# A change to a kernel

A Trainium2 kernel in raw Bass. Each change is traced through the code before it is run; then its result is given, and at the end why.

## The inputs

From the reference program:

~~~python
kernel_name = 'mk_flamingo_gated_d1_seqx_r4_ce8df3'
~~~

The reference program's inputs, by name, type and shape:

~~~text
x: float32 [4, 512, 512]
ctx_1024: float32 [4, 512, 256]
g_xattn: float32 [1]
g_ffn: float32 [1]
L0_xattn_in_proj_w: float32 [512, 256]
L0_xattn_conv_w: float32 [512, 4]
L0_xattn_conv_b: float32 [512]
L0_xattn_x_proj_w: float32 [48, 512]
L0_xattn_dt_proj_w: float32 [512, 16]
L0_xattn_dt_proj_b: float32 [512]
L0_xattn_A_log: float32 [512, 16]
L0_xattn_D: float32 [512]
L0_ffn_gate_w: float32 [16, 512]
L0_ffn_w13: float32 [16, 704, 512]
L0_ffn_w2: float32 [16, 512, 352]
L0_ffn_sw13: float32 [1408, 512]
L0_ffn_sw2: float32 [512, 704]
~~~

## The kernel

This version passes the check below. Parts that the changes do not touch are left out, as marked.

~~~python
from contextlib import ExitStack
import concourse.bass as bass
from concourse import mybir
F32 = mybir.dt.float32
F32R = mybir.dt.float32r
I32 = mybir.dt.int32
U32 = mybir.dt.uint32
ALU = mybir.AluOpType
ACT = mybir.ActivationFunctionType
AX = mybir.AxisListType
P = 128
NB, L, H = 4, 512, 512
DM, DI, DS, DR, DC = 256, 512, 16, 16, 4
J = DI // P
TC = L // P
KC = DM // P
E, TOPK, I = 16, 6, 352
# ... lines 18 to 25 left out
TT = TOKENS // P
# ... lines 27 to 31 left out
HALF = TT // 2
# ... lines 33 to 40 left out
PE_LEAD = {0: [("inproj", "pre", 0), ("inproj", "pre", 1), ("inproj", "pre", 2), ("inproj", "pre", 3), ("xproj", "pre", 0), ("xproj2", "pre", 0), ("inproj", "next", 0), ("dt", "pre", 0), ("dt", "pre", 1), ("dt", "pre", 2), ("dt", "pre", 3), ("bt", "pre", 0), ("dut", "pre", 0), ("dut", "pre", 1), ("dut", "pre", 2), ("dut", "pre", 3)]}
PE_FIRST = {0: [("inproj", "pre", 1)], 1: [("inproj", "pre", 2)], 2: [("inproj", "pre", 3)], 4: [("xproj", "pre", 0), ("xproj2", "pre", 0)],
            5: [("dt", "pre", 0)], 6: [("dt", "pre", 1), ("dt", "pre", 2)], 7: [("dt", "pre", 3)], 8: [("bt", "pre", 0)],
            9: [("inproj", "next", 0), ("inproj", "next", 1)], 10: [("inproj", "next", 2)], 11: [("inproj", "next", 3)], 12: [("dut", "pre", 0)],
            13: [("dut", "pre", 1)], 14: [("szt", "own", 0), ("dut", "pre", 2), ("szt", "own", 1), ("szt", "own", 2)],
            15: [("dut", "pre", 3), ("szt", "own", 3)]}
PE_SECOND = {0: [("xproj", "pre", 0), ("xproj2", "pre", 0)], 2: [("dt", "pre", 0), ("dt", "pre", 1)], 3: [("dt", "pre", 2)],
             5: [("dt", "pre", 3), ("bt", "pre", 0)], 7: [("inproj", "next", 0)],
             8: [("xlt", "epi", 0), ("inproj", "next", 1), ("xlt", "epi", 1), ("inproj", "next", 2)], 9: [("xlt", "epi", 2)],
             10: [("inproj", "next", 3), ("xlt", "epi", 3)], 11: [("gate", "epi", 0), ("dut", "pre", 0)], 12: [("gate2", "epi", 0)],
             13: [("dut", "pre", 1), ("szt", "own", 0)], 14: [("dut", "pre", 2), ("szt", "own", 1)],
             15: [("szt", "own", 2), ("dut", "pre", 3), ("szt", "own", 3)]}
PE_THIRD = {0: [("xproj", "pre", 0), ("xproj2", "pre", 0)], 1: [("dt", "pre", 0), ("dt", "pre", 1)], 3: [("dt", "pre", 2)], 5: [("dt", "pre", 3)],
            8: [("bt", "pre", 0), ("xlt", "epi", 0)],
            9: [("xlt", "epi", 1), ("xlt", "epi", 2), ("xlt", "epi", 3), ("gate", "epi", 0), ("dut", "pre", 0), ("gate2", "epi", 0)],
            12: [("dut", "pre", 1), ("szt", "own", 0), ("dut", "pre", 2), ("szt", "own", 1)], 13: [("szt", "own", 2), ("dut", "pre", 3)],
# ... lines 57 to 98 stand in the diff
            15: [("gate", "end", 1), ("match", "last", 0), ("gate", "end", 2), ("match", "last", 1)]}
POOL_LEAD = {0: [("delta", "pre", 0), ("delta", "pre", 1), ("delta", "pre", 2), ("du", "pre", 0), ("du", "pre", 1), ("delta", "pre", 3), ("du", "pre", 2), ("du", "pre", 3)]}
POOL_FIRST = {6: [("delta", "pre", 0)], 8: [("delta", "pre", 1), ("du", "pre", 0)], 11: [("delta", "pre", 2), ("du", "pre", 1), ("du", "pre", 2)],
              13: [("delta", "pre", 3)], 14: [("du", "pre", 3)]}
POOL_SECOND = {0: [("x2", "epi", 0), ("x2", "epi", 1)], 2: [("x2", "epi", 2)], 5: [("x2", "epi", 3)], 6: [("delta", "pre", 0), ("delta", "pre", 1)],
               7: [("delta", "pre", 2), ("delta", "pre", 3), ("du", "pre", 0)], 11: [("du", "pre", 1)], 12: [("du", "pre", 2)],
               14: [("du", "pre", 3)]}
POOL_THIRD = {0: [("x2", "epi", 0), ("x2", "epi", 1)], 1: [("x2", "epi", 2)], 2: [("x2", "epi", 3), ("delta", "pre", 0)], 5: [("delta", "pre", 1)],
              7: [("delta", "pre", 2)], 8: [("du", "pre", 0)], 9: [("delta", "pre", 3), ("du", "pre", 1)], 11: [("du", "pre", 2)],
              12: [("du", "pre", 3)]}
POOL_LAST = {2: [("x2", "epi", 0), ("x2", "epi", 1), ("x2", "epi", 2), ("x2", "epi", 3)]}
SP_LEAD = {0: [("load", "next", 0), ("xrow", "pre", 0), ("xproj", "pre", 0)]}
SP_FIRST = {0: [("load", "next", 0)], 6: [("xrow", "pre", 0)], 7: [("xproj", "pre", 0)]}
SP_SECOND = {0: [("load", "next", 0)], 2: [("xproj", "pre", 0)], 3: [("x2", "epi", 0)], 7: [("rows", "epi", 0), ("xrow", "pre", 0)]}
SP_THIRD = {2: [("xproj", "pre", 0)], 3: [("x2", "epi", 0)], 7: [("rows", "epi", 0), ("xrow", "pre", 0)], 12: [("weights", "late", 0)]}
SP_LAST = {3: [("x2", "epi", 0)], 6: [("rows", "epi", 0)], 9: [("weights", "late", 0)], 15: [("weights", "end", 0)]}
# ... lines 115 to 117 left out
ACT_WORK = by_run(ACT_LEAD, ACT_FIRST, ACT_SECOND, ACT_THIRD, ACT_LAST)
DVE_WORK = by_run(DVE_LEAD, DVE_FIRST, DVE_SECOND, DVE_THIRD, DVE_LAST)
POOL_WORK = by_run(POOL_LEAD, POOL_FIRST, POOL_SECOND, POOL_THIRD, POOL_LAST)
SP_WORK = by_run(SP_LEAD, SP_FIRST, SP_SECOND, SP_THIRD, SP_LAST)
def batch_steps(work, b):
    out = []
    for n in range(DS):
        if b >= 0:
            out.append(("step", b, n))
        for kind, whose, i in work[b].get(n, ()):
            q = {"pre": b + 1, "next": b + 2, "epi": b - 1, "late": b - 2, "end": b - 1, "last": b, "own": b, "both": b}[whose]
# ... lines 129 to 131 left out
def bank_order():
    out = {}
    for b in range(-1, NB):
        for kind, q, i in batch_steps(PE_WORK, b):
            if kind not in ("step", "gate2", "xproj2"):
# ... lines 137 to 140 left out
def use(kind, i, q):
    return ORDER[kind, i, q] % 2, ORDER[kind, i, q] // 2
def stage_a(eng, work, handlers, between=None):
    def run(b):
        for kind, q, i in batch_steps(work, b):
            if kind in handlers:
                handlers[kind](q, i)
    run(-1)
    if between:
        between()
    for b in range(NB):
        run(b)
def mamba_moe(nc, x, ctxT, g_x, g_f, inT, convw, convb, xpT, dtwT, dtb, alog, dvec,
# ... lines 154 to 156 left out
    c_d = nc.dram_tensor("c_rows", (NB, DS, L), F32, kind="Internal").ap()
# ... lines 158 to 161 left out
    with ExitStack() as ctx:
        def alloc(stack, name, shape, dt=F32):
            return stack.enter_context(nc.sbuf_tensor(name, shape, dt))
        def sem(name):
            return ctx.enter_context(nc.semaphore(name))
        banks = [ctx.enter_context(nc.psum_tensor(f"bank{i}", [P, 512], F32)) for i in range(8)]
        ysum, dbu, misc = banks[0:4], banks[4:6], banks[6:8]
# ... lines 169 to 181 left out
        rank = alloc(ctx, "rank", [P, E, TT])
# ... lines 183 to 194 left out
        sw = alloc(mem, "sw", [P, J, L])
# ... lines 196 to 214 left out
        delta, duT, u = (delta0, delta1), (duT0, duT1), (u0, u1)
        iota16 = alloc(mem, "iota16", [P, DS])
        cw = alloc(mem, "cw", [P, J, DC])
        cb = alloc(mem, "cb", [P, J])
        dtbias = alloc(mem, "dtbias", [P, J])
        dsk = alloc(mem, "dsk", [P, J])
        aneg = alloc(mem, "aneg", [P, J, DS])
        aexp = alloc(mem, "aexp", [P, J, DS])
# ... lines 223 to 237 left out
        nmr = alloc(mem, "nmr", [P, TC])
# ... lines 239 to 241 left out
        btn = alloc(mem, "btn", [P, TC, DS])
        btc = alloc(mem, "btc", [P, TC, DS])
# ... lines 244 to 293 left out
        xrow_in = sem("xrow_in")
        full = [sem("misc_full0"), sem("misc_full1")]
        gone = [sem("misc_gone0"), sem("misc_gone1")]
        stats_done = sem("stats_done")
        lnv_done = sem("lnv_done")
        lnv2_done = sem("lnv2_done")
        rstd_done = sem("rstd_done")
        nmr_done = sem("nmr_done")
        bst_done = sem("bst_done")
        conv_done = sem("conv_done")
        silu_done = sem("silu_done")
        siluz_done = sem("siluz_done")
# ... lines 306 to 312 stand in the diff
        sw_done = sem("sw_done")
        st_done = sem("st_done")
        delta_done = sem("delta_done")
        du_done = sem("du_done")
        btc_done = sem("btc_done")
        g_done = sem("g_done")
        turned = sem("turned")
        dA_done = sem("dA_done")
        scanned = sem("scanned")
        hc_done = sem("hc_done")
        summed = sem("summed")
        y_done = sem("y_done")
# ... lines 325 to 373 left out
        def at_least(eng, s, v):
            if isinstance(v, int) and v <= 0:
                return
            eng.wait_ge(s, v)
        waited = {e: sem(f"waited_{e}") for e in ("sp", "act", "dve", "pe", "pool")}
        def apart(eng, s, v, who):
            at_least(eng, s, v)
            if not isinstance(v, int):
                eng.sem_inc(waited[who], 1)
# ... lines 383 to 395 left out
        def of_first(stage, j, q):
            return ysum[j] if q == 0 else misc[use(stage, j, q)[0]]
        block = ctx.enter_context(nc.Block())
        @block.sync
        def _(sp):
            lead = [(inw, inT.rearrange("(k p) e -> p k e", p=P)), (cw, convw.rearrange("(j p) c -> p j c", p=P)),
                    (cb, convb.rearrange("(j p) -> p j", p=P))]
            consts = [(xpw, xpT.rearrange("(k p) m -> p k m", p=P)), (dtw, dtwT), (dtbias, dtb.rearrange("(j p) -> p j", p=P)),
# ... lines 404 to 415 left out
            def load(q, _):
                if q == 0:
                    return
                bank, m = use("inproj", 3, q - 1)
                sp.wait_ge(full[bank], m + 1)
# ... lines 421 to 427 left out
            def xproj(q, _):
                bank, m = use("xproj", 0, q)
                apart(sp, gone[bank], m + 1, "sp")
                sp.dma_start(c_d[bass.ds(q, 1)].rearrange("a n t -> (a n) t"), xd[CP:CP + DS, :]).then_inc(cd_stored, 16)
            def c_row(b, n):
                if n == 0:
                    apart(sp, cd_stored, 16 * (b + 1), "sp")
                apart(sp, hc_done, (b * DS + n - 3) * J, "sp")
                src = c_d[bass.ds(b, 1), n, :].rearrange("a t -> (a t)")
                sp.dma_start(crow[:, n % 4, :], src.partition_broadcast(P)).then_inc(crow_in[n % 4], 16)
            def step(b, n):
                if n + 3 < DS:
                    c_row(b, n + 3)
                elif b < NB - 1:
                    c_row(b + 1, n + 3 - DS)
                if b == NB - 1 and n == 2:
                    sp.wait_ge(dA_done, b * DS * J)
                    sp.wait_ge(g_done, b * DS)
                    sp.wait_ge(summed, (b - 1) * DS * J + J * J)
                    fetch(0)
                if b == NB - 1 and n == DS - 1:
                    bank, m = use("szt", 3, b)
                    sp.wait_ge(full[bank], m + 1)
                    for t in range(4):
                        x_load(t)
            def x2(b, _):
# ... lines 454 to 467 left out
            def fetch(e):
                at_least(sp, wl_done, e)
# ... lines 470 to 477 left out
            stage_a(sp, SP_WORK, {"load": load, "xrow": xrow_, "xproj": xproj, "step": step, "x2": x2, "rows": rows, "weights": weights}, first_rows)
            x2(NB - 1, 0)
# ... lines 480 to 494 left out
        def _(act):
# ... lines 496 to 503 left out
            def evacuate(stage, i, q, dst, cols, parts=P):
                bank, m = use(stage, i, q)
                apart(act, full[bank], m + 1, "act")
                nc.scalar.copy(dst, misc[bank][0:parts, 0:cols]).then_inc(gone[bank], 1)
            def rstd_(b, _):
                own = not (isinstance(b, int) and b == NB)
                before = not (isinstance(b, int) and b == 0)
                if own:
                    apart(act, stats_done, b + 1, "act")
                    nc.scalar.activation(lnv[:], bag[:, :, 1], ACT.Ln, bias=eps[:]).then_inc(lnv_done, 1)
                if before:
                    apart(act, bag2_done, b, "act")
                    nc.scalar.activation(lnv2[:], bag2[:, :, 1], ACT.Ln, bias=eps[:]).then_inc(lnv2_done, 1)
                if own:
# ... lines 518 to 522 left out
            def inproj(q, j):
                bank, m = use("inproj", j, q)
                act.wait_ge(full[bank], m + 1)
                if j == 0:
                    at_least(act, summed, (q - 2) * DS * J + J * J if q > 1 else 0)
                nc.scalar.activation(u[q % 2][:, j, :], of_first("inproj", j, q)[:], ACT.Copy, scale=cw[:, j, 3:4]).then_inc(tap_done, 1)
            def silu(q, _):
                for j in range(J):
                    bank, m = use("inproj", j, q)
                    act.wait_ge(gone[bank], m + 1)
                    uj = u[q % 2][:, j, :]
                    nc.scalar.activation(uj, uj, ACT.Silu, bias=cb[:, j:j + 1]).then_inc(silu_done, 1)
            def exp_and_ln(*_):
                act.preload_act_table_set(EXP_AND_LN)
            def siluz(b, _):
                apart(act, nmr_done, b + 1, "act")
                if b > 0:
                    bank, m = use("szt", 3, b - 1)
                    act.wait_ge(full[bank], m + 1)
                for j in range(J):
                    nc.scalar.activation(sz[:, j, :], xrow[:, bass.ds(b % 2, 1), j, :].rearrange("p a t -> p (a t)"),
                                         ACT.Silu, bias=nmr[:, j:j + 1], scale=rstd[:, j:j + 1]).then_inc(siluz_done, 1)
            def xproj(q, _):
                at_least(act, cd_stored, 16 * q)
                if not (isinstance(q, int) and q == 0):
                    bank, m = use("bt", 0, q - 1)
                    act.wait_ge(full[bank], m + 1)
                evacuate("xproj", 0, q, xd[:], L, XP)
                if q == 0:
                    setup()
            def bt(q, _):
                evacuate("bt", 0, q, btn[:].rearrange("p c n -> p (c n)"), TC * DS)
            def decay(q, j):
                bank, m = use("dt", j, q)
# ... lines 557 to 565 stand in the diff
                    at_least(act, xadd_done, TC * (q - 1))
                act.wait_ge(se_done, J * q + j + 1)
                nc.scalar.activation(du[:, j, :], sw[:, j, :], ACT.Ln, bias=one[:]).then_inc(sw_done, 1)
            def norm(b, _):
                act.wait_ge(nmr2_done, b + 1)
                act.wait_ge(rows_stored, 16 * (b + 1))
# ... lines 572 to 582 stand in the diff
                at_least(act, y_done, TC * (b - 1) + t + 1)
                nc.scalar.activation(szT[:, t, :], misc[bank][:], ACT.Copy, scale=tgx[:, 0:1]).then_inc(gone[bank], 1)
                act.sem_inc(szt_done, 1)
            def step(b, n):
                if n == 0:
                    bank, m = use("dut", 3, b)
                    act.wait_ge(gone[bank], m + 1)
                    at_least(act, g_done, DS * b)
                    nc.scalar.copy(btc[:], btn[:]).then_inc(btc_done, 1)
                    apart(act, btc_done, b + 1, "act")
                    bank, m = use("dut", 2, b)
                    apart(act, gone[bank], m + 1, "act")
                    apart(act, delta_done, J * (b + 1), "act")
                apart(act, turned, J * (b * DS + n - 1), "act")
                for t in range(TC - 1):
                    g = nc.scalar.activation(gt[:, n % 2, t, :], duT[b % 2][:, t, :],
                                             ACT.Copy, scale=btc[:, t, n:n + 1])
                g = nc.scalar.activation(bdiag[:, n % 2, :], ident[:], ACT.Copy, scale=btc[:, TC - 1, n:n + 1])
                g.then_inc(g_done, 1)
                if b == 0 and n == 0:
                    act.wait_ge(setup_dve, 2)
                for j in range(J):
                    at_least(act, scanned, (b * DS + n - 2) * J + j + 1)
                    nc.scalar.activation(dA[:, 4 * (n % 2) + j, :], delta[b % 2][:, j, :],
                                         ACT.Exp, scale=aneg[:, j, n:n + 1]).then_inc(dA_done, 1)
                if b == NB - 1 and n == 7:
                    act.wait_ge(delta_done, J * NB)
                    act.wait_ge(summed, (b - 1) * DS * J + J * J)
                    split_high(0, 0)
            def xlt(b, t):
                evacuate("xlt", t, b, xlT[:, t, :, :].rearrange("p k m -> p (k m)"), H)
            def gate(b, _):
                bank, m = use("gate", 0, b)
                act.wait_ge(gone[bank], m + 1)
                nc.scalar.activation(ex[:], lgs[:], ACT.Exp).then_inc(exp_done, 1)
            def split_high(e, t):
                mine = WCOLS if isinstance(e, int) else WCOLS - SHARE
                apart(act, raw_in, 16 * (e + 1), "act")
# ... lines 621 to 627 stand in the diff
                act.dma_start(wraw[:], wall[bass.ds(e, 1)].rearrange("a p c -> p (a c)")).then_inc(raw_in, 16)
            def x_high(t, s):
                act.wait_ge(xt_turned, t + 1)
                at_least(act, up_done, t - 1)
                nc.scalar.copy(xh[:, s, :], banks[4][:]).then_inc(xh_done, 1)
            def gate_up(t, s):
                act.wait_ge(up_done, t + 1)
                at_least(act, am_done, t - 1)
                nc.scalar.activation(sg[:, s, :], banks[2 * s][:, 0:I], ACT.Silu).then_inc(sg_done, 1)
            def a_high(t, s):
                act.wait_ge(am_turned, t + 1)
                at_least(act, down_done, t - 1)
                nc.scalar.copy(ah[:, s, :], banks[5][:, 0:IP]).then_inc(ah_done, 1)
            def y_out(t, slot):
# ... lines 642 to 644 left out
                nc.scalar.copy(ys[:, slot, :], banks[7][:]).then_inc(ys_done, 1)
# ... lines 646 to 649 left out
            def last_xlt(t):
                act.wait_ge(epi_full, t + 1)
                nc.scalar.copy(xlT[:, t, :, :].rearrange("p k m -> p (k m)"), banks[6][:]).then_inc(epi_gone, 1)
# ... lines 653 to 655 left out
            for t in range(1, PEELED):
# ... lines 657 to 666 left out
                if t == 2:
                    norm(NB - 1, 0)
# ... lines 669 to 697 left out
        def _(pool):
            def step(b, n):
                pool.wait_ge(crow_in[n % 4], 16 * (b * (DS // 4) + n // 4 + 1))
                for j in range(J):
                    i = (b * DS + n) * J + j
                    pool.wait_ge(scanned, i + 1)
                    at_least(pool, summed, i - 3)
                    nc.gpsimd.tensor_tensor(hc[:, j, :], hs[:, j, :], crow[:, n % 4, :], ALU.mult).then_inc(hc_done, 1)
                if b == NB - 1 and n >= 8:
                    if n == 8:
                        pool.wait_ge(wh_done, 2)
                        pool.wait_ge(delta_done, J * NB)
                        pool.wait_ge(cd_stored, 16 * NB)
                        pool.wait_ge(summed, b * DS * J + J * J)
                    low_piece(0, n - 8, 8)
            def low_piece(e, k, pieces):
                size, base = WCOLS // pieces, (e % 2) * 2 * WCOLS
                at = k * size
                low = nc.gpsimd.tensor_tensor(w[:, base + WCOLS + at:base + WCOLS + at + size], wraw[:, at:at + size],
                                              w[:, base + at:base + at + size], ALU.subtract)
                if k == pieces - 1:
                    low.then_inc(wl_done, 1)
            def x2_(b, t):
                pool.wait_ge(y_done, TC * b + t + 1)
# ... lines 722 to 728 stand in the diff
                pool.wait_ge(st_done, i + 1)
                nc.gpsimd.tensor_tensor(dj, dj, (st1, st2)[j % 2][:], ALU.subtract).then_inc(raised, 1)
            def du_(q, j):
                i = J * q + j
                pool.wait_ge(delta_done, i + 1)
                pool.wait_ge(silu_done, i + 1)
                nc.gpsimd.tensor_tensor(du[:, j, :], delta[q % 2][:, j, :], u[q % 2][:, j, :], ALU.mult).then_inc(du_done, 1)
            stage_a(pool, POOL_WORK, {"step": step, "x2": x2_, "delta": delta_, "du": du_})
            def split_low(e):
                at = (e % 2) * 2 * WCOLS
                apart(pool, wh_done, 2 * (e + 1), "pool")
                nc.gpsimd.tensor_tensor(columns(w, at + WCOLS, WCOLS), wraw[:], columns(w, at, WCOLS), ALU.subtract).then_inc(wl_done, 1)
# ... lines 741 to 749 left out
            def add(t, s):
# ... lines 751 to 754 left out
                pool.indirect_dma_start(out_rows, bass.IndirectOffsetOnAxis(ap=which, axis=0), ys[:, s, :], None,
                                        bounds_check=TOKENS - 1, oob_is_err=False, compute_op=ALU.add).then_inc(added[s], 16)
# ... lines 757 to 778 left out
            for t in range(NS):
                if t == NS - 3:
                    pool.wait_ge(wts_stored, 16 * NB)
                for late in FIRST_ROWS.get(t, ()):
                    gather(late, late % 4)
# ... lines 784 to 787 left out
                add(t, t % 4)
# ... lines 789 to 795 left out
            with pool.Fori(0, groups - 2) as i:
                for k in range(4):
# ... lines 798 to 801 left out
                    add(t, k)
            rest = tiles_but_12(pool) + 4
            for k in range(8):
# ... lines 805 to 808 left out
                add(rest + k, k % 4)
        @block.vector
        def _(dve):
# ... lines 812 to 826 left out
            def stats(q, _):
# ... lines 828 to 836 left out
            def nmr_(b, _):
                if b > 0:
                    dve.wait_ge(rstd2_done, b)
                    at_least(dve, norm_done, TC * (b - 1))
                    nc.vector.scalar_tensor_tensor(out=nmr2[:], in0=bag2[:, :, 0], scalar=-1.0, in1=rstd2[:],
                                                   op0=ALU.mult, op1=ALU.mult).then_inc(nmr2_done, 1)
                if b < NB:
                    dve.wait_ge(rstd_done, b + 1)
                    nc.vector.scalar_tensor_tensor(out=nmr[:], in0=bag[:, :, 0], scalar=-1.0, in1=rstd[:],
                                                   op0=ALU.mult, op1=ALU.mult).then_inc(nmr_done, 1)
            def inproj(q, j):
                bank, m = use("inproj", j, q)
                dve.wait_ge(tap_done, J * q + j + 1)
                uj = u[q % 2][:, j, :]
                for k in (2, 1, 0):
                    late = 3 - k
                    if late > 1:
                        dve.wait_ge(conv_done, 2 * (J * q + j) + late - 1)
                    nc.vector.scalar_tensor_tensor(out=uj[:, late:L], in0=of_first("inproj", j, q)[:, 0:L - late], scalar=cw[:, j, k:k + 1],
# ... lines 856 to 861 stand in the diff
                at_least(dve, raised, 2 * (i - 1))
                nc.vector.tensor_scalar((st1, st2)[j % 2][:], sw[:, j, :], 1.0, -1.0, ALU.add, ALU.add).then_inc(st_done, 1)
            def delta_(q, j):
                i, dj = J * q + j, delta[q % 2][:, j, :]
                dve.wait_ge(sw_done, i + 1)
                dve.wait_ge(raised, 2 * (i + 1))
                nc.vector.tensor_tensor(dj, dj, du[:, j, :], ALU.add).then_inc(delta_done, 1)
            def step(b, n):
                for j in range(J):
                    i = (b * DS + n) * J + j
                    dve.wait_ge(dA_done, i + 1)
                    dve.wait_ge(turned, i + 1)
                    at_least(dve, hc_done, i - 3)
                    nc.vector.tensor_tensor_scan(hs[:, j, :], dA[:, 4 * (n % 2) + j, :], dbu[j % 2][:], 0.0,
                                                 ALU.mult, ALU.add).then_inc(scanned, 1)
            def y_(b, _):
                if b == NB - 1:
                    bank, m = use("szt", 3, b)
                else:
                    bank, m = use("dut", 3, b + 1)
                dve.wait_ge(full[bank], m + 1)
                bank, m = use("szt", 3, b)
                dve.wait_ge(gone[bank], m + 1)
                dve.wait_ge(summed, (b + 1) * DS * J)
# ... lines 886 to 890 left out
            def stats2(b, _):
# ... lines 892 to 895 left out
            def gate(b, part):
# ... lines 897 to 903 left out
                if part == 0:
                    bank, m = (0, 0) if last else use("gate", 0, b)
                    at = banks[6] if last else misc[bank]
# ... lines 907 to 909 left out
                    else:
                        dve.wait_ge(full[bank], m + 1)
                    chained(nc.vector.tensor_reduce(mx[:], logits, AX.X, ALU.max))
                    nc.vector.tensor_tensor(lgs[:], logits, mx[:].unsqueeze(2).to_broadcast([P, TC, E]),
                                            ALU.subtract).then_inc(epi_gone if last else gone[bank], 1)
# ... lines 915 to 920 left out
                chained(nc.vector.tensor_reduce(sm[:], ex[:], AX.X, ALU.add))
# ... lines 922 to 931 left out
            def gate_late(b, chained):
# ... lines 933 to 936 left out
                chained(nc.vector.tensor_reduce(chosen, eq[:], AX.X, ALU.add))
                chained(nc.vector.tensor_tensor(sc[:], chosen, sc[:], ALU.mult))
                chained(nc.vector.tensor_reduce(s6[:], m8[:, :, 0:TOPK], AX.X, ALU.add))
                chained(nc.vector.tensor_scalar(s6[:], s6[:], 1e-20, None, ALU.add))
                chained(nc.vector.reciprocal(r6[:], s6[:]))
                chained(nc.vector.tensor_scalar(r6g[:], r6[:], tgf[:, 0:1], None, ALU.mult))
                at_least(dve, wts_stored, 16 * b)
# ... lines 944 to 949 left out
            def rank_tokens(part, counts, done, value):
# ... lines 951 to 953 left out
                own, sums = rank[:, :, at:at + HALF], upto[:, :, at:at + HALF]
                if part == 0:
                    chained(nc.vector.memset(rank[:], 0.0))
                chained(nc.vector.tensor_copy(own, total))
                chained(nc.vector.tensor_tensor_scan(upto[:].rearrange("p e c -> p (e c)"), reset[:].rearrange("p e c -> p (e c)"),
                                                     rank[:].rearrange("p e c -> p (e c)"), 0.0, ALU.mult, ALU.add))
                chained(nc.vector.tensor_tensor(place[:], sums, own, ALU.subtract))
                nc.vector.tensor_tensor(ranki[:], place[:], before, ALU.add).then_inc(done, 1)
# ... lines 962 to 964 left out
            def place_tokens():
                chained(nc.vector.tensor_scalar(highi[:], ranki[:], 7, None, ALU.arith_shift_right))
                chained(nc.vector.tensor_scalar(lowi[:], ranki[:], P - 1, None, ALU.bitwise_and))
                chained(nc.vector.scalar_tensor_tensor(out=place[:], in0=lowi[:], scalar=float(NR), in1=highi[:], op0=ALU.mult, op1=ALU.add))
                chained(nc.vector.tensor_tensor(place[:], place[:], first_e[:].unsqueeze(2).to_broadcast([P, E, HALF]), ALU.add))
            def match_choices(q):
                mine = place[:, :, q % 2 * TC:(q % 2 + 1) * TC].rearrange("p e c -> p c e")
                chained(nc.vector.tensor_tensor(eqb[:], choice[:, q * TC:(q + 1) * TC].unsqueeze(3).to_broadcast([P, TC, TOPK, E]),
                                                iotab[:].unsqueeze(1).unsqueeze(1).to_broadcast([P, TC, TOPK, E]), ALU.is_equal))
                chained(nc.vector.tensor_tensor(eqb[:], eqb[:], mine.unsqueeze(2).to_broadcast([P, TC, TOPK, E]), ALU.mult))
                chained(nc.vector.tensor_reduce(posf[:], eqb[:], AX.X, ALU.add))
                nc.vector.tensor_copy(posi[:, q * TC * TOPK:(q + 1) * TC * TOPK].rearrange("p (k c) -> p c k", c=TC),
                                      posf[:]).then_inc(pos_ready, 1)
            def rank_early(b, _):
                bank, m = use("count", 0, b)
                dve.wait_ge(plan_in, 16 * N_PLAN)
                dve.wait_ge(full[bank], m + 1)
                rank_tokens(0, misc[bank], gone[bank], m + 1)
# ... lines 983 to 989 stand in the diff
                chained(nc.vector.tensor_copy(count_e[:], upto[:, :, TT - 1]))
                chained(nc.vector.tensor_tensor(over[:], count_e[:].unsqueeze(2).to_broadcast([P, E, TT]),
                                                steps[:].unsqueeze(1).to_broadcast([P, E, TT]), ALU.is_gt))
                chained(nc.vector.tensor_reduce(tiles_e[:], over[:], AX.X, ALU.add))
                chained(nc.vector.tensor_scalar(tiles_e[:], tiles_e[:], 1.0, None, ALU.max))
                chained(nc.vector.tensor_tensor_scan(end_e[:], one_e[:], tiles_e[:], float(NS), ALU.mult, ALU.add))
                chained(nc.vector.tensor_scalar(lasti[:], end_e[:, E - 1:E], 3.0, None, ALU.add))
                chained(nc.vector.tensor_scalar(fours[:, 0:1], lasti[:], 2, None, ALU.arith_shift_right))
                chained(nc.vector.tensor_scalar(fours[:, 1:2], fours[:, 0:1], 4.0, -12.0, ALU.mult, ALU.add))
                chained(nc.vector.tensor_scalar(fours[:, 0:1], fours[:, 0:1], -float(NS // 4), None, ALU.add))
            def number_experts():
                chained(nc.vector.tensor_tensor(past[:], tileno[:, 0, :].unsqueeze(2).to_broadcast([P, NT, E - 1]),
                                                end_e[:, 0:E - 1].unsqueeze(1).to_broadcast([P, NT, E - 1]), ALU.is_ge))
                chained(nc.vector.tensor_reduce(slot[:], past[:], AX.X, ALU.add))
            def number_tiles():
                chained(nc.vector.tensor_tensor(past[:], past[:], tiles_e[:, 0:E - 1].unsqueeze(1).to_broadcast([P, NT, E - 1]), ALU.mult))
                chained(nc.vector.tensor_reduce(begin[:], past[:], AX.X, ALU.add))
                chained(nc.vector.tensor_tensor(begin[:], tileno[:, 0, :], begin[:], ALU.subtract))
                chained(nc.vector.scalar_tensor_tensor(out=column[:], in0=slot[:], scalar=float(TT), in1=begin[:], op0=ALU.mult, op1=ALU.add))
                chained(nc.vector.tensor_scalar(meta[:, 4, :], column[:], float(-NS), 0.0, ALU.add, ALU.max))
            def fill_table():
                chained(nc.vector.tensor_tensor(slot[:], slot[:], tileno[:, 1, :], ALU.add))
                chained(nc.vector.tensor_scalar(meta[:, 0, :], slot[:], 1.0, None, ALU.add))
# ... lines 1013 to 1020 left out
                nc.vector.scalar_tensor_tensor(out=meta[:, 2, :], in0=slot[:], scalar=1.0, in1=fresh[:],
                                               op0=ALU.add, op1=ALU.mult).then_inc(meta_ready, 1)
            def x_low(t, s):
                dve.wait_ge(xh_done, t + 1)
                at_least(dve, up_done, t - 1)
                nc.vector.tensor_tensor(xl[:, s, :], banks[4][:], xh[:, s, :], ALU.subtract).then_inc(xl_done, 1)
            def take_weight(t, s4, m=None):
# ... lines 1028 to 1032 left out
                at_least(dve, am_done, t - 1)
# ... lines 1034 to 1041 left out
            def multiply(t, s):
                dve.wait_ge(sg_done, t + 1)
                dve.wait_ge(cc_done, t + 1)
                at_least(dve, am_turned, t - 1)
                nc.vector.scalar_tensor_tensor(out=am[:, s, 0:I], in0=sg[:, s, :], scalar=cc[:, s:s + 1],
                                               in1=banks[1 + 2 * s][:, 0:I], op0=ALU.mult, op1=ALU.mult).then_inc(am_done, 1)
            def a_low(t, s):
                dve.wait_ge(ah_done, t + 1)
                at_least(dve, down_done, t - 1)
# ... lines 1051 to 1067 left out
            def tile(t, s4, gathers=False, adds=False, m=None):
# ... lines 1069 to 1071 left out
                if isinstance(t, int) and t < NS:
                    for late in FIRST_ROWS.get(t, ()):
                        gather_ids(late, late % 4)
# ... lines 1075 to 1082 left out
            y_(NB - 1, 0)
# ... lines 1084 to 1088 left out
            stats2(NB - 1, 0)
            dve.wait_ge(pad_done, 1)
            multiply(0, 0)
            for t in range(1, PEELED):
# ... lines 1093 to 1103 left out
                if 6 <= t < 9:
                    gate(NB - 1, t - 6)
# ... lines 1106 to 1139 left out
        def _(pe):
            pe.wait_ge(lead_in, 16 * N_LEAD)
            def claim(stage, i, q, own=False):
                bank, m = use(stage, i, q)
                if not own:
                    at_least(pe, gone[bank], m)
                return misc[bank], full[bank]
            def inproj(q, j):
                pe.wait_ge(ctx_in, 16 * (q + 1))
                _, done = claim("inproj", j, q, q == 0)
                for k in range(KC):
                    mm = nc.tensor.matmul(of_first("inproj", j, q)[:], inw[:, k, j * P:(j + 1) * P], ctxt[:, k, :], start=k == 0, stop=k == KC - 1)
# ... lines 1152 to 1160 left out
            def xproj(q, _):
                bank, _ = claim("xproj", 0, q)
                project(q, bank, range(0, J // 2))
            def xproj2(q, _):
                bank, _ = use("xproj", 0, q)
                project(q, misc[bank], range(J // 2, J)).then_inc(full[bank], 1)
            def dt(q, j):
                if j == 0:
                    xb, xm = use("xproj", 0, q)
                    pe.wait_ge(gone[xb], xm + 1)
                _, done = claim("dt", j, q, q == 0)
                if q == 0:
                    pe.wait_ge(gone[use("inproj", j, 0)[0]], use("inproj", j, 0)[1] + 1)
                nc.tensor.matmul(of_first("dt", j, q)[:], dtw[:, j * P:(j + 1) * P], xd[DTP:DTP + DR, :], start=True, stop=True).then_inc(done, 1)
            def bt(q, _):
                bank, done = claim("bt", 0, q)
                if not (isinstance(q, int) and q == 0):
                    apart(pe, btc_done, q, "pe")
                for t in range(TC):
                    mm = nc.tensor.transpose(bank[:, t * DS:(t + 1) * DS], xd[BP:BP + DS, t * P:(t + 1) * P], ident[BP:BP + DS, BP:BP + DS])
                mm.then_inc(done, 1)
            def dut(q, j):
                pe.wait_ge(du_done, J * q + j + 1)
                bank, done = claim("dut", j, q)
                for t in range(TC):
                    mm = nc.tensor.transpose(bank[:, t * P:(t + 1) * P], du[:, j, t * P:(t + 1) * P], ident[:])
                mm.then_inc(done, 1)
# ... lines 1188 to 1191 left out
            def add_product(b, n, j):
                cols = slice(j * P, (j + 1) * P)
                if n == 0 and j == 0:
                    at_least(pe, y_done, TC * b)
# ... lines 1196 to 1198 left out
                pe.wait_ge(hc_done, (b * DS + n) * J + j + 1)
                for t in range(TC):
                    mm = nc.tensor.matmul(ysum[t][:, cols], hc[:, j, t * P:(t + 1) * P], ident[:], start=n == 0 and j == 0, stop=n == DS - 1,
                                          is_transpose=True, skip_group_check=True)
                mm.then_inc(summed, 1)
            def step(b, n):
                before = (b, n - 1) if n else None if isinstance(b, int) and b == 0 else (b - 1, DS - 1)
                pe.wait_ge(g_done, b * DS + n + 1)
                for j in range(J):
                    at_least(pe, scanned, (b * DS + n) * J + j - 1)
                    for t in range(TC):
                        if t < TC - 1:
                            mm = nc.tensor.transpose(dbu[j % 2][:, t * P:(t + 1) * P], gt[:, n % 2, t, j * P:(j + 1) * P], ident[:])
                        else:
                            mm = nc.tensor.matmul(dbu[j % 2][:, t * P:(t + 1) * P], duT[b % 2][:, t, j * P:(j + 1) * P],
# ... lines 1214 to 1217 left out
            def szt(b, t):
                pe.wait_ge(siluz_done, J * (b + 1))
                bank, done = claim("szt", t, b)
# ... lines 1221 to 1223 left out
            def xlt(b, t):
                pe.wait_ge(norm_done, TC * b + t + 1)
                bank, done = claim("xlt", t, b)
# ... lines 1227 to 1229 left out
            def gate(b, _):
                xb, xm = use("xlt", 3, b)
                pe.wait_ge(gone[xb], xm + 1)
                bank, _ = claim("gate", 0, b)
                gate_tiles(bank, 0)
            def gate2(b, _):
                bank, m = use("gate", 0, b)
                gate_tiles(misc[bank], TC // 2).then_inc(full[bank], 1)
# ... lines 1238 to 1252 left out
            stage_a(pe, PE_WORK, {"xproj2": xproj2, "count": count, "inproj": inproj, "xproj": xproj, "bt": bt, "dt": dt, "dut": dut, "step": step,
                                 "szt": szt, "xlt": xlt, "gate": gate, "gate2": gate2})
            def last_xlt(t):
                pe.wait_ge(norm_done, TC * (NB - 1) + t + 1)
                if t == 0:
                    pe.wait_ge(gone[0], ENDS[0])
# ... lines 1259 to 1270 left out
            def turn_x(t, s, m=None):
                rows_in(pe, t, s, m, "pe")
                if isinstance(t, int) and t == 0:
                    pe.wait_ge(scanned, NB * DS * J - 1)
                at_least(pe, xl_done, t)
# ... lines 1276 to 1278 left out
            def up(t, s, chunks, off):
                gate_bank, up_bank = banks[2 * s], banks[1 + 2 * s]
                if chunks[0] == 0:
                    pe.wait_ge(xl_done, t + 1)
                    at_least(pe, am_done, t - 1)
# ... lines 1284 to 1291 left out
            def turn_a(t, s):
                pe.wait_ge(am_done, t + 1)
                at_least(pe, al_done, t)
# ... lines 1295 to 1297 left out
            def down(t, s, off):
                pe.wait_ge(al_done, t + 1)
                at_least(pe, ys_done, t)
                if isinstance(t, int) and t == 0:
                    pe.wait_ge(gone[1], ENDS[1])
# ... lines 1303 to 1322 left out
            for j in range(J - 1):
                add_product(NB - 1, DS - 1, j)
            turn_x(0, 0)
            add_product(NB - 1, DS - 1, J - 1)
# ... lines 1327 to 1356 left out
def kernel(**inputs):
# ... lines 1358 to 1365 left out
    xpT[:, BP:BP + DS] = xp[DR:DR + DS].T
    xpT[:, CP:CP + DS] = xp[DR + DS:].T
# ... lines 1368 to 1379 left out
    arrays = {
# ... lines 1381 to 1384 left out
        "ident_d": np.eye(P, dtype=np.float32), "iota_d": np.tile(np.arange(DS, dtype=np.float32), (P, 1)),
# ... lines 1386 to 1396 left out
~~~

## The check

Each version is built for the chip and then run in the instruction-level simulator with its race detector on. The run must end, and the outputs must be finite and agree with the reference within bounds. A version can fail by a data race, a semaphore race, a deadlock, NaN or inf, wrong values, a read of memory that it has not written, or a refusal by the build. The simulator fills memory that was never written with NaN and refuses most reads of bytes that still belong to an earlier tile.

## Change 1, to the kernel above

~~~diff
--- before.py
+++ after.py
@@ -57,42 +57,45 @@
             14: [("szt", "own", 3)]}
 PE_LAST = {4: [("xlt", "epi", 0), ("xlt", "epi", 1)], 8: [("xlt", "epi", 2), ("xlt", "epi", 3)], 9: [("szt", "own", 0), ("gate", "epi", 0)],
            11: [("szt", "own", 1), ("gate2", "epi", 0)], 12: [("szt", "own", 2)], 13: [("count", "last", 0), ("szt", "own", 3)]}
-ACT_LEAD = {0: [("inproj", "pre", 0), ("inproj", "pre", 1), ("inproj", "pre", 2), ("inproj", "pre", 3), ("silu", "pre", 0), ("xproj", "pre", 0), ("inproj", "next", 0), ("decay", "pre", 0), ("decay", "pre", 1), ("decay", "pre", 2), ("softplus", "pre", 0), ("decay", "pre", 3), ("softplus", "pre", 1), ("bt", "pre", 0), ("softplus", "pre", 2), ("softplus", "pre", 3), ("dut", "pre", 0), ("dut", "pre", 1), ("dut", "pre", 2), ("dut", "pre", 3)]}
+ACT_LEAD = {0: [("inproj", "pre", 0), ("inproj", "pre", 1), ("inproj", "pre", 2), ("inproj", "pre", 3), ("silu", "pre", 0), ("xproj", "pre", 0), ("inproj", "next", 0), ("decay", "pre", 0), ("decay", "pre", 1), ("decay", "pre", 2), ("softplus", "pre", 0), ("decay", "pre", 3), ("softplus", "pre", 1), ("bt", "pre", 0), ("softplus", "pre", 2), ("softplus", "pre", 3)]}
 ACT_FIRST = {1: [("inproj", "pre", 1)], 2: [("inproj", "pre", 2)], 4: [("inproj", "pre", 3)],
              5: [("rstd", "both", 0), ("silu", "pre", 0), ("table", "pre", 0)], 6: [("xproj", "pre", 0)],
              7: [("decay", "pre", 0), ("decay", "pre", 1), ("decay", "pre", 2)],
              9: [("decay", "pre", 3), ("softplus", "pre", 0), ("bt", "pre", 0), ("softplus", "pre", 1), ("softplus", "pre", 2), ("inproj", "next", 0), ("inproj", "next", 1)],
              11: [("inproj", "next", 2)], 12: [("inproj", "next", 3)], 13: [("silu", "next", 0), ("siluz", "own", 0), ("table", "own", 0)],
-             14: [("dut", "pre", 0), ("dut", "pre", 1), ("softplus", "pre", 3), ("szt", "own", 0), ("dut", "pre", 2)],
-             15: [("szt", "own", 1), ("szt", "own", 2), ("dut", "pre", 3), ("szt", "own", 3)]}
+             14: [("softplus", "pre", 3), ("szt", "own", 0)], 15: [("szt", "own", 1), ("szt", "own", 2), ("szt", "own", 3)]}
 ACT_SECOND = {1: [("xproj", "pre", 0)], 4: [("decay", "pre", 0), ("decay", "pre", 1), ("decay", "pre", 2)], 7: [("decay", "pre", 3)],
               8: [("softplus", "pre", 0), ("softplus", "pre", 1), ("rstd", "both", 0), ("inproj", "next", 0), ("bt", "pre", 0)],
               9: [("norm", "epi", 0), ("inproj", "next", 1), ("softplus", "pre", 2), ("xlt", "epi", 0), ("xlt", "epi", 1), ("inproj", "next", 2), ("softplus", "pre", 3)],
               10: [("xlt", "epi", 2)], 11: [("inproj", "next", 3)],
-              12: [("xlt", "epi", 3), ("silu", "next", 0), ("siluz", "own", 0), ("table", "own", 0), ("dut", "pre", 0)],
-              14: [("szt", "own", 0), ("dut", "pre", 1)],
-              15: [("szt", "own", 1), ("dut", "pre", 2), ("szt", "own", 2), ("dut", "pre", 3), ("gate", "epi", 0), ("szt", "own", 3)]}
+              12: [("xlt", "epi", 3), ("silu", "next", 0), ("siluz", "own", 0), ("table", "own", 0)], 14: [("szt", "own", 0)],
+              15: [("szt", "own", 1), ("szt", "own", 2), ("gate", "epi", 0), ("szt", "own", 3)]}
 ACT_THIRD = {2: [("xproj", "pre", 0)], 3: [("decay", "pre", 0)], 4: [("decay", "pre", 1), ("softplus", "pre", 0)], 5: [("decay", "pre", 2)],
              6: [("rstd", "both", 0)], 7: [("softplus", "pre", 1), ("softplus", "pre", 2)], 9: [("norm", "epi", 0), ("decay", "pre", 3)],
              10: [("xlt", "epi", 0), ("bt", "pre", 0), ("softplus", "pre", 3), ("xlt", "epi", 1), ("xlt", "epi", 2), ("xlt", "epi", 3), ("siluz", "own", 0), ("table", "own", 0)],
-             11: [("dut", "pre", 0)], 13: [("gate", "epi", 0), ("dut", "pre", 1), ("szt", "own", 0), ("szt", "own", 1), ("dut", "pre", 2)],
-             14: [("dut", "pre", 3)], 15: [("szt", "own", 2), ("szt", "own", 3)]}
+             13: [("gate", "epi", 0), ("szt", "own", 0), ("szt", "own", 1)], 15: [("szt", "own", 2), ("szt", "own", 3)]}
 ACT_LAST = {5: [("rstd", "both", 0), ("norm", "epi", 0)], 6: [("xlt", "epi", 0)], 8: [("xlt", "epi", 1)],
             9: [("siluz", "own", 0), ("table", "own", 0), ("xlt", "epi", 2), ("xlt", "epi", 3), ("szt", "own", 0)],
             13: [("szt", "own", 1), ("szt", "own", 2), ("gate", "epi", 0)], 14: [("szt", "own", 3)]}
-DVE_LEAD = {0: [("inproj", "pre", 0), ("inproj", "pre", 1), ("inproj", "pre", 2), ("inproj", "pre", 3), ("inproj", "next", 0), ("excess", "pre", 0), ("excess", "pre", 1), ("excess", "pre", 2), ("stats", "pre", 0), ("delta", "pre", 0), ("excess", "pre", 3), ("delta", "pre", 1), ("delta", "pre", 2), ("delta", "pre", 3)]}
-DVE_FIRST = {1: [("inproj", "pre", 1)], 2: [("inproj", "pre", 2)], 4: [("inproj", "pre", 3)], 6: [("excess", "pre", 0), ("excess", "pre", 1)],
-             9: [("delta", "pre", 0), ("inproj", "next", 0), ("inproj", "next", 1)], 10: [("excess", "pre", 2), ("nmr", "both", 0)],
+DVE_LEAD = {0: [("inproj", "pre", 0), ("inproj", "pre", 1), ("inproj", "pre", 2), ("inproj", "pre", 3), ("inproj", "next", 0), ("floor", "pre", 0), ("excess", "pre", 0), ("floor", "pre", 1), ("excess", "pre", 1), ("floor", "pre", 2), ("excess", "pre", 2), ("stats", "pre", 0), ("delta", "pre", 0), ("floor", "pre", 3), ("excess", "pre", 3), ("delta", "pre", 1), ("delta", "pre", 2), ("delta", "pre", 3), ("dut", "pre", 0), ("dut", "pre", 1), ("dut", "pre", 2), ("dut", "pre", 3)]}
+DVE_FIRST = {1: [("inproj", "pre", 1)], 2: [("inproj", "pre", 2)], 4: [("inproj", "pre", 3)],
+             6: [("floor", "pre", 0), ("floor", "pre", 1), ("floor", "pre", 2), ("excess", "pre", 0), ("excess", "pre", 1)],
+             8: [("floor", "pre", 3)], 9: [("delta", "pre", 0), ("inproj", "next", 0), ("inproj", "next", 1)],
+             10: [("excess", "pre", 2), ("nmr", "both", 0)],
              11: [("inproj", "next", 2), ("delta", "pre", 1), ("inproj", "next", 3), ("delta", "pre", 2)], 12: [("excess", "pre", 3)],
-             14: [("delta", "pre", 3)], 15: [("stats", "pre", 0)]}
-DVE_SECOND = {0: [("y", "epi", 0)], 2: [("x2", "epi", 0)], 3: [("excess", "pre", 0)], 5: [("x2", "epi", 1)], 6: [("x2", "epi", 2), ("x2", "epi", 3)],
+             13: [("dut", "pre", 0), ("dut", "pre", 1)], 14: [("delta", "pre", 3), ("dut", "pre", 2)], 15: [("stats", "pre", 0), ("dut", "pre", 3)]}
+DVE_SECOND = {0: [("y", "epi", 0)], 2: [("x2", "epi", 0)], 3: [("floor", "pre", 0), ("floor", "pre", 1), ("floor", "pre", 2), ("excess", "pre", 0)],
+              5: [("x2", "epi", 1)], 6: [("floor", "pre", 3), ("x2", "epi", 2), ("x2", "epi", 3)],
               7: [("excess", "pre", 1), ("excess", "pre", 2), ("stats2", "epi", 0), ("nmr", "both", 0), ("excess", "pre", 3), ("inproj", "next", 0)],
-              8: [("delta", "pre", 0), ("inproj", "next", 1)], 9: [("inproj", "next", 2)], 10: [("inproj", "next", 3)], 11: [("delta", "pre", 1)],
-              12: [("delta", "pre", 2), ("gate", "epi", 0), ("delta", "pre", 3)], 15: [("stats", "pre", 0)]}
-DVE_THIRD = {0: [("y", "epi", 0)], 2: [("x2", "epi", 0), ("x2", "epi", 1), ("excess", "pre", 0)],
-             4: [("excess", "pre", 1), ("x2", "epi", 2), ("x2", "epi", 3), ("stats2", "epi", 0), ("delta", "pre", 0)], 5: [("excess", "pre", 2)],
-             6: [("nmr", "both", 0)], 8: [("gate", "late", 1), ("delta", "pre", 1), ("excess", "pre", 3)],
-             9: [("delta", "pre", 2), ("gate", "late", 2)], 10: [("gate", "epi", 0)], 12: [("stats", "pre", 0), ("delta", "pre", 3)]}
+              8: [("delta", "pre", 0), ("inproj", "next", 1)], 9: [("inproj", "next", 2)], 10: [("inproj", "next", 3)],
+              11: [("delta", "pre", 1), ("dut", "pre", 0)], 12: [("delta", "pre", 2), ("gate", "epi", 0), ("delta", "pre", 3)],
+              13: [("dut", "pre", 1)], 14: [("dut", "pre", 2)], 15: [("stats", "pre", 0), ("dut", "pre", 3)]}
+DVE_THIRD = {0: [("y", "epi", 0)], 2: [("floor", "pre", 0), ("x2", "epi", 0), ("x2", "epi", 1), ("excess", "pre", 0)], 3: [("floor", "pre", 1)],
+             4: [("floor", "pre", 2), ("excess", "pre", 1), ("x2", "epi", 2), ("x2", "epi", 3), ("stats2", "epi", 0), ("delta", "pre", 0)],
+             5: [("excess", "pre", 2)], 6: [("nmr", "both", 0)],
+             8: [("floor", "pre", 3), ("gate", "late", 1), ("delta", "pre", 1), ("excess", "pre", 3)], 9: [("delta", "pre", 2), ("gate", "late", 2)],
+             10: [("gate", "epi", 0), ("dut", "pre", 0)], 12: [("stats", "pre", 0), ("delta", "pre", 3), ("dut", "pre", 1), ("dut", "pre", 2)],
+             13: [("dut", "pre", 3)]}
 DVE_LAST = {0: [("y", "epi", 0)],
             3: [("x2", "epi", 0), ("x2", "epi", 1), ("x2", "epi", 2), ("x2", "epi", 3), ("stats2", "epi", 0), ("nmr", "both", 0)],
             7: [("gate", "late", 1)], 9: [("gate", "late", 2)], 11: [("gate", "epi", 0)], 13: [("rank", "last", 0)],
@@ -306,7 +309,7 @@
         cd_stored = sem("cd_stored")
         crow_in = [sem(f"crow_in{i}") for i in range(4)]
         tap_done = sem("tap_done")
-        floor_done = sem("floor_done")
+        abs_done = sem("abs_done")
         raised = sem("raised")
         nmr2_done = sem("nmr2_done")
         se_done = sem("se_done")
@@ -557,9 +560,8 @@
                 if j == 0:
                     at_least(act, delta_done, J * q)
                 act.wait_ge(full[bank], m + 1)
-                nc.scalar.activation(delta[q % 2][:, j, :], of_first("dt", j, q)[:], ACT.Relu, bias=dtbias[:, j:j + 1]).then_inc(floor_done, 1)
-                nc.scalar.activation(sw[:, j, :], of_first("dt", j, q)[:], ACT.Abs, bias=dtbias[:, j:j + 1]).then_inc(gone[bank], 1)
-                act.wait_ge(gone[bank], m + 1)
+                nc.scalar.activation(sw[:, j, :], of_first("dt", j, q)[:], ACT.Abs, bias=dtbias[:, j:j + 1]).then_inc(abs_done, 1)
+                act.wait_ge(abs_done, J * q + j + 1)
                 nc.scalar.activation(sw[:, j, :], sw[:, j, :], ACT.Exp, scale=-1.0).then_inc(se_done, 1)
             def softplus(q, j):
                 if j == 0:
@@ -572,11 +574,6 @@
                 for t in range(TC):
                     nc.scalar.activation(rowb[:, t, 0:H], xrow[:, b % 2, t, :], ACT.Identity, bias=nmr2[:, t:t + 1],
                                          scale=rstd2[:, t:t + 1]).then_inc(norm_done, 1)
-            def dut(q, j):
-                bank, m = use("dut", j, q)
-                apart(act, full[bank], m + 1, "act")
-                nc.scalar.copy(duT[q % 2][:, :, j * P:(j + 1) * P],
-                               misc[bank][:].rearrange("p (c t) -> p c t", t=P)).then_inc(gone[bank], 1)
             def szt(b, t):
                 bank, m = use("szt", t, b)
                 act.wait_ge(full[bank], m + 1)
@@ -621,7 +618,7 @@
                 apart(act, down_done, t, "act")
                 nc.scalar.copy(columns(w, (e % 2) * 2 * WCOLS, mine), wraw[:, 0:mine]).then_inc(wh_done, 2 if mine == WCOLS else 1)
             stage_a(act, ACT_WORK, {"table": exp_and_ln, "rstd": rstd_, "inproj": inproj, "silu": silu, "siluz": siluz, "xproj": xproj, "bt": bt,
-                                    "decay": decay, "softplus": softplus, "norm": norm, "dut": dut, "szt": szt, "step": step,
+                                    "decay": decay, "softplus": softplus, "norm": norm, "szt": szt, "step": step,
                                     "xlt": xlt, "gate": gate})
             def fetch(e):
                 act.wait_ge(wl_done, e)
@@ -722,7 +719,8 @@
                 nc.gpsimd.tensor_tensor(xrow[:, b % 2, t, :], y[:, t, :], xrow[:, b % 2, t, :], ALU.add).then_inc(xadd_done, 1)
             def delta_(q, j):
                 i, dj = J * q + j, delta[q % 2][:, j, :]
-                pool.wait_ge(floor_done, i + 1)
+                bank, m = use("dt", j, q)
+                pool.wait_ge(gone[bank], m + 1)
                 pool.wait_ge(se_done, i + 1)
                 nc.gpsimd.tensor_tensor(dj, dj, sw[:, j, :], ALU.add).then_inc(raised, 1)
                 pool.wait_ge(raised, 2 * i + 1)
@@ -856,6 +854,20 @@
                                                    in1=uj[:, late:L], op0=ALU.mult, op1=ALU.add).then_inc(conv_done if k else gone[bank], 1)
             def row(a, q, j):
                 return a[:, bass.ds(q % 2, 1), j, :].rearrange("p a t -> p (a t)")
+            def floor(q, j):
+                bank, m = use("dt", j, q)
+                dve.wait_ge(abs_done, J * q + j + 1)
+                if j == 0:
+                    at_least(dve, dA_done, DS * J * (q - 1))
+                nc.vector.tensor_scalar(delta[q % 2][:, j, :], of_first("dt", j, q)[:], dtbias[:, j:j + 1], 0.0, ALU.add,
+                                        ALU.max).then_inc(gone[bank], 1)
+            def dut(q, j):
+                bank, m = use("dut", j, q)
+                dve.wait_ge(full[bank], m + 1)
+                if j == 0:
+                    at_least(dve, g_done, DS * (q - 1))
+                nc.vector.tensor_copy(duT[q % 2][:, :, j * P:(j + 1) * P],
+                                      misc[bank][:].rearrange("p (c t) -> p c t", t=P)).then_inc(gone[bank], 1)
             def excess(q, j):
                 i = J * q + j
                 dve.wait_ge(se_done, i + 1)
@@ -983,7 +995,7 @@
                 place_tokens()
             def match_early(b, q):
                 match_choices(q)
-            stage_a(dve, DVE_WORK, {"rank": rank_early, "match": match_early, "stats": stats, "inproj": inproj, "excess": excess, "delta": delta_, "step": step, "y": y_,
+            stage_a(dve, DVE_WORK, {"rank": rank_early, "match": match_early, "stats": stats, "inproj": inproj, "excess": excess, "floor": floor, "dut": dut, "delta": delta_, "step": step, "y": y_,
                                     "x2": x2_, "nmr": nmr_, "stats2": stats2, "gate": gate}, setup)
             def count_tiles():
                 chained(nc.vector.memset(one_e[:], 1.0))
~~~

### Trace

1. Hunks in order.
   - ACT tables: all `("dut", …)` entries leave.
   - DVE tables: `("floor", …)` and `("dut", …)` entries enter. PE and Pool tables are unchanged, so `ORDER` and the bank numbers are unchanged.
   - Semaphore `floor_done` becomes `abs_done`.
   - `decay`: the Relu into `delta` goes. Abs now increments `abs_done` instead of `gone[bank]`, and Exp waits on it.
   - ACT `dut` and its handler go.
   - Pool `delta_`: waits for `gone[bank] >= m + 1` of dt instead of `floor_done`.
   - DVE gains `floor` (dt bank to `delta[q%2]`) and `dut` (misc bank to `duT[q%2]`), each incrementing `gone[bank]`, plus handlers.

2. Legality. `tensor_scalar` in `floor` has one PSUM fp32 input, an SBUF output, a `[P,1]` scalar `dtbias[:, j:j+1]` and the immediate 0.0. VectorE may read one tensor from PSUM. max(x+bias, 0) equals Relu(x+bias). `tensor_copy` in `dut` has the same two views that `scalar.copy` had.

3. Who loads `dtbias` before DVE reads it? SP loads it among `consts`. ACT's Abs also reads it, after `setup()` in `xproj(0)`, whose body is left out. `floor` waits for `abs_done >= J*q+j+1`, so it follows an ACT instruction that already needed those bytes. Closed through ACT.

4. Do ACT and DVE meet in one dt bank? Abs reads the bank and increments `abs_done` on completion; `floor` starts after that and alone increments `gone`. PE's next claim therefore follows both reads. For q=0 the data is in `ysum[j]`. PE first writes `ysum` for y in `step(0,1)`, behind `hc_done`, behind `scanned`, and DVE runs its lead floors before its first scan.

5. `gone` counts in the lead, taking `ORDER` as the PE order (its body is partly left out). Bank 0: inproj0, inproj2, xproj, dt0, dt2, bt, dut1, dut3. Bank 1: inproj1, inproj3, next0, dt1, dt3, dut0, dut2. dt at q=0 has `own` true and skips the claim. Could `floor(0,1)` raise `gone[1]` out of turn with next0? Both increments now sit on DVE, next0 first (to 3), then floor1 (to 4). On bank 0, ACT's xproj makes 3, PE's dt0 waits `gone[xb] >= 3`, then floor0 makes 4 and floor2 makes 5. bt claims 5, and ACT makes 6 after it. Pool's waits of 4, 4, 5, 5 each name exactly the right floor.

6. `delta[q%2]` overwrite. Readers of batch q-2 are ACT's dA and Pool's `du_`. `floor` j=0 waits `dA_done >= 64*(q-1)`: 0 for q=1, 64 for q=2, 128 for q=3. `du_` of q-2 precedes PE's dut, whose `full` DVE has itself awaited. Pool's in-place add follows `gone`, and DVE's `delta_` follows `raised`. `sw` is still guarded by `delta_done >= J*q` on ACT.

7. `duT[q%2]` overwrite. Readers are ACT's g and PE's direct matmul of `duT[b%2][:, 3]`. `dut` waits `g_done >= 16*(q-1)`, which covers ACT. Does anything cover PE? `dut(q)` stands at n>=10 of run q-1, and DVE's own scans waited `turned >= i + 1` through the whole of batch q-2, later than those matmuls. Closed.

8. Reads of `duT` by ACT. `step(b,0)` waits `gone` for dut3 and dut2. The two use different banks: lead 0/1; first run dut0 A, dut1 B, dut2 B, dut3 A; second Y, X, X, Y; third B, A, A, B. Cumulative counts thus cover dut0 and dut1 too. PE's read follows `g_done`.

9. Waits removed with ACT's dut were on `full[dut]`. Softplus of the next batch overwrites `du`, which PE's dut reads; ACT `step(b,0)` still waits for `gone` of dut3, which follows that `full`. Reuse of `u` at "next" follows the same wait. The removed wait on `gone` in `decay` ordered Abs before Exp; `abs_done` does it.

10. Deadlock in the lead. DVE: floor0, excess0, floor1, excess1, floor2, excess2, stats, delta0, floor3, excess3, delta1. ACT reaches decay3 before softplus1. delta0 needs softplus0, which ACT gives before decay3. excess3 needs `raised >= 4`, Pool's delta 0 and 1, both fed. Pool's du1 needs delta1, which follows excess3; that waits on no later Pool item.

11. First run, b=0. DVE n=6: floor0..2 wait for ACT's n=7. ACT step 7 needs `turned` through n=6, given by PE step 6 before dt1, dt2. dt2 claims dt0's bank, freed by floor0, before DVE reaches floor2. floor3 at DVE n=8 needs decay3 at ACT n=9, which needs PE step 8 only. dut0, dut1 at DVE 13 match PE 12, 13. PE 14 is szt0, dut2, szt1, szt2: szt0 takes dut0's bank, dut2 dut1's, szt2 waits for DVE's dut2 at 14. Before that DVE needs delta3, from ACT's softplus3 at 14, ahead of szt0 there. PE's dut3 at 15 claims szt1's bank, freed at ACT 15. No circle.

12. Second run. floor0..2 at DVE 3 need ACT 4, which needs PE step 3. dt2 at PE 3 needs floor0 only. floor3 at DVE 6 needs ACT 7, which needs PE step 6. dut0 at DVE 11 waits behind PE's gate, which needs ACT's xlt3 at n=12. ACT step 12 needs `scanned` through n=10 and `turned` through n=11, both done before. PE's gate also needs next3's `gone`, from DVE 10. dut1 at 13 claims gate's bank, freed at DVE 12.

13. Third run. floor2 at DVE 4 needs decay2 at ACT 5, after softplus0 at ACT 4, which waits `xadd_done >= 8`. Could that need DVE's x2 behind floor2? It is incremented by Pool's x2 at n<=2, behind `y_done` from DVE n=0. floor3 at DVE 8 needs decay3 at ACT 9 behind norm, which needs `nmr2_done` (DVE 6) and `rows_stored` (SP 7 of the second run, body left out). dut0 at DVE 10 follows the gate, filled by gate2 after PE's dut0. dut1, dut2 at DVE 12 match PE 12: dut2 needs dut1's `gone`, given just before. szt1 needs ACT 13, whose step needs PE step 12 only. dut3 at DVE 13 claims szt1's bank, freed at ACT 13; du3 on Pool 12 follows delta3 at DVE 12.

14. Last run has no "pre" work. `fetch(0)` and `split_high` still wait for `dA_done`, `g_done` and `delta_done`, which cover the new DVE writes to the buffers of batch 2.

15. Weighing. No fault appeared. The riskiest access is DVE writing `duT[q % 2]` while PE may still read its last block; `dve.wait_ge(turned, i + 1)` in `step` closes it, together with `at_least(dve, g_done, DS * (q - 1))`. What remains is the table order around hidden bodies such as `rows`, where a cycle could hide. The forecast is a pass.

Verdict before the run: it passes the check (chance of passing: 86 in 100).

### Result

The version passed the check.

## Why change 1 passed

A near version deadlocked:

~~~text
DeadlockException: Deadlock detected!
simulate(): machine quiescent with 42 timeline(s) still parked — deadlock:
  core 0 I-121: parked on SemWait { wait: SyncWait { sync_type: semaphore, id: 138, ant_name: Some("hc_done"), wait_mode: sem_ge_imm, wait_value: Some(60), wait_reg: None }, receive_overhead_ns: 0 }
  core 0 I-2612: parked on SemWait { wait: SyncWait { sync_type: semaphore, id: 137, ant_name: Some("scanned"), wait_mode: sem_ge_imm, wait_value: Some(57), wait_reg: None }, receive_overhead_ns: 8 }
[cut]
~~~

From that version to this one:

~~~diff
--- before.py
+++ after.py
@@ -84,5 +84,5 @@
              10: [("excess", "pre", 2), ("nmr", "both", 0)],
              11: [("inproj", "next", 2), ("delta", "pre", 1), ("inproj", "next", 3), ("delta", "pre", 2)], 12: [("excess", "pre", 3)],
-             13: [("dut", "pre", 0), ("dut", "pre", 1), ("dut", "pre", 2)], 14: [("delta", "pre", 3), ("dut", "pre", 3)], 15: [("stats", "pre", 0)]}
+             13: [("dut", "pre", 0), ("dut", "pre", 1)], 14: [("delta", "pre", 3), ("dut", "pre", 2)], 15: [("stats", "pre", 0), ("dut", "pre", 3)]}
 DVE_SECOND = {0: [("y", "epi", 0)], 2: [("x2", "epi", 0)], 3: [("floor", "pre", 0), ("floor", "pre", 1), ("floor", "pre", 2), ("excess", "pre", 0)],
               5: [("x2", "epi", 1)], 6: [("floor", "pre", 3), ("x2", "epi", 2), ("x2", "epi", 3)],
@@ -90,5 +90,5 @@
               8: [("delta", "pre", 0), ("inproj", "next", 1)], 9: [("inproj", "next", 2)], 10: [("inproj", "next", 3)],
               11: [("delta", "pre", 1), ("dut", "pre", 0)], 12: [("delta", "pre", 2), ("gate", "epi", 0), ("delta", "pre", 3)],
-              13: [("dut", "pre", 1)], 14: [("dut", "pre", 2), ("dut", "pre", 3)], 15: [("stats", "pre", 0)]}
+              13: [("dut", "pre", 1)], 14: [("dut", "pre", 2)], 15: [("stats", "pre", 0), ("dut", "pre", 3)]}
 DVE_THIRD = {0: [("y", "epi", 0)], 2: [("floor", "pre", 0), ("x2", "epi", 0), ("x2", "epi", 1), ("excess", "pre", 0)], 3: [("floor", "pre", 1)],
              4: [("floor", "pre", 2), ("excess", "pre", 1), ("x2", "epi", 2), ("x2", "epi", 3), ("stats2", "epi", 0), ("delta", "pre", 0)],
~~~

Moving `dut` to DVE puts a wait on PE's `full[bank]` into the queue that runs the scans. PE's `step` waits for those scans: `at_least(pe, scanned, (b * DS + n) * J + j - 1)`. At b=0, n=14, j=2 that is 57, the first scan of DVE's step 14. So a DVE `dut` must not stand at an earlier n than PE's.

The passing `DVE_FIRST` keeps this with `14: [("delta", "pre", 3), ("dut", "pre", 2)], 15: [("stats", "pre", 0), ("dut", "pre", 3)]`; PE has dut 2 at 14 and dut 3 at 15.

The near version had dut 2 at DVE 13. DVE then waits before its step 14 for a bank that PE fills only after step 14, and PE needs scan 57. The message shows `scanned` at 57, a value that PE's step and Pool's step 14 both want. `hc_done` at 60 is likely SP's `c_row` for batch 1, n=2: (16 + 2 - 3) * 4. Dut 3 at DVE 14 against PE 15, in the first and second runs, breaks the same rule; that alone was not run. The rule comes from the code.

On a chip. No chip run of this version is shown, and a pass in the simulator leaves that open.

The trace in hindsight. The forecast was right. Steps 11 to 13, comparing table positions, decided it, but none quoted PE's wait on `scanned`, and step 15 named `duT` reuse, not dut placement, as the main risk. ACT's `turned` wait is J * (b * DS + n - 1), steps before n-1 only. False:
- Step 11: "ACT step 7 needs `turned` through n=6": 24, through n=5. "needs PE step 8 only": PE step 7, which dt3 follows.
- Step 12: "which needs PE step 6": PE step 5, which dt3 follows. "`turned` through n=11": through n=10.
- Step 13: "whose step needs PE step 12 only": through n=11.

All err towards stricter waits, so no conclusion changes. Steps 3, 5 and 13 leaned on left-out bodies; the pass settles step 13's doubt about `rows` for the simulator.

To carry over. When an evacuation moves to the engine whose scans the producer waits for, compare both work tables per run: the consumer's wait must not stand at an earlier step than the producer's fill, because the producer's own step needs that step's first scans.
